# A change to a kernel

A Trainium2 kernel in raw Bass. Each change is traced through the code before it is run; then its result is given, and at the end why.

## The inputs

The reference program's inputs, by name, type and shape:

~~~text
x: float32 [8, 64, 2048]
ctx_4096: float32 [8, 1601, 2048]
L0_attn_w_q: float32 [2048, 4096]
L0_attn_w_k: float32 [2048, 1024]
L0_attn_w_v: float32 [2048, 1024]
L0_attn_w_o: float32 [4096, 2048]
L0_ffn_A_w: float32 [512, 2048]
L0_ffn_B_w: float32 [2048, 512]
L0_ffn_Wq_w: float32 [16, 2048]
L0_ffn_keys: float32 [64, 16]
~~~

## The kernel

This version passes the check below. Parts that the changes do not touch are left out, as marked.

~~~python
import concourse.bass as bass
from concourse import mybir
from contextlib import ExitStack
from dataclasses import dataclass
F32 = mybir.dt.float32
F32R = mybir.dt.float32r
I32 = mybir.dt.int32
ALU = mybir.AluOpType
ACT = mybir.ActivationFunctionType
AX = mybir.AxisListType
P = 128
B, LQ, D = 8, 64, 2048
LK = 1601
DC = D // P
NCOL = D // 512
EPS = 1e-5
ROWS = B * LQ
RT = ROWS // P
FREE_AT = 16512 + 384
DECODER_AT = FREE_AT + 4 * RT * D
# ... lines 21 to 24 left out
HALVES, SIDES = 2, 2
STAGES = HALVES * B
SQ = 32
UNIT = 13
UNITS = SIDES * STAGES
# ... lines 30 to 35 left out
SIDE_COLS = SQ * UNIT
PIECES = (0, 6, UNIT)
NPIECE = len(PIECES) - 1
EVENTS = NPIECE + 1
LEFT_BLOCK = UNIT - 1
QUADRANTS = P // SQ
WRAP = SQ * (QUADRANTS - 1)
LEFT_AT = COLS[1] + WRAP
QUEUE_QUADS = ((0, 1), (2, 3))
CHUNKS_ALL = DC * STAGES
# ... lines 46 to 53 left out
A_OPS, B_OPS = QUADRANTS, SIDES * QUADRANTS
BATCH_OPS = A_OPS + B_OPS
# ... lines 56 to 59 left out
def pieces_of(u):
    return range(NPIECE) if u % SIDES else range(NPIECE - 1, NPIECE)
# ... lines 62 to 73 left out
def piece_loads(u, g):
    n = 0
    for v in range(u % PLACES, u + 1, PLACES):
        n += sum(len(piece_runs(v, g, i)) for i in range(QUADRANTS) if g in pieces_of(v))
        n += g == NPIECE - 1 and has_left(v)
# ... lines 79 to 87 left out
def kernel_program(nc, x, ctx, w_q, w_k, w_v, w_o, a_w, b_w, wq_w, keys, out):
    x1 = nc.dram_tensor("x1_scratch", (ROWS, D), F32, kind="Internal").ap()
    x1_norm = nc.dram_tensor("x1_norm_scratch", ((RT - 1) * P, D), F32, kind="Internal").ap()
    stack = ExitStack()
    with stack:
        row_bn = stack.enter_context(nc.sbuf_tensor("row_bn", [P, RT, NCOL, 6], F32))
        ps = stack.enter_context(nc.psum_tensor("ps", [P, 8, 512], F32))
        ident = nc.alloc_sbuf_tensor_at("ident", [P, P], F32, offset=IDENT_AT)
        ident_ready = stack.enter_context(nc.semaphore("ident_ready"))
        rows = [nc.alloc_sbuf_tensor_at(f"rows{r}", [P, D], F32, offset=at) for r, at in enumerate(ROWS_HOME)]
        ahead = [nc.alloc_sbuf_tensor_at(f"ahead{r}", [P, D], F32, offset=at) for r, at in enumerate(AHEAD_HOME)]
        over, cross = cross_attention(nc, stack, x.rearrange("b q d -> (b q) d"), ctx, x1, x1_norm, ps, ident, ident_ready,
                                      rows, ahead, row_bn, FREE_AT, IDENT_AT)
        rest, first_load, first_split, first_masks, first_low = decoder(nc, stack, x1, w_q, w_k, w_v, w_o, a_w, b_w, wq_w, keys, ps, ident, ident_ready,
                                                rows, ahead, row_bn, DECODER_AT, over, out.rearrange("b q d -> (b q) d"))
        block = stack.enter_context(nc.Block())
        @block.sync
        def _(sp):
            cross[0](sp, first_load)
            rest[0](sp)
        @block.gpsimd
        def _(pool):
            make_identity(nc, pool, ident, ident_ready)
            first_masks(pool)
            cross[4](pool, first_low)
            rest[1](pool)
        @block.scalar
        def _(act):
            cross[1](act, first_split)
            rest[2](act)
        @block.vector
        def _(dve):
            cross[2](dve)
            rest[3](dve)
        @block.tensor
        def _(pe):
            cross[3](pe)
            rest[4](pe)
def make_identity(nc, pool, ident, sem):
    pool.memset(ident[:], 0.0).then_inc(sem, 1)
    pool.wait_ge(sem, 1)
    pool.affine_select(out=ident[:], in_=ident[:], compare_op=ALU.not_equal, fill=1.0, base=0,
                       pattern=[[-1, P]], channel_multiplier=1).then_inc(sem, 1)
def keep_busy(pe, out, ident, n):
    for _ in range(n):
        pe.transpose(out, ident[:], ident[:])
def rsqrt_steps(dve, w, var):
    yield dve.tensor_scalar(w[:, 1:2], var, EPS, None, ALU.add)
    yield dve.tensor_scalar(w[:, 2:3], w[:, 1:2], -0.5, None, ALU.mult)
    yield dve.tensor_scalar(w[:, 3:4].bitcast(I32), w[:, 1:2].bitcast(I32), 1, None, ALU.logical_shift_right)
    yield dve.tensor_scalar(w[:, 0:1].bitcast(I32), w[:, 3:4].bitcast(I32), -1, 0x5f3759df, ALU.mult, ALU.add)
    for _ in range(3):
        yield dve.tensor_scalar(w[:, 3:4], w[:, 0:1], w[:, 0:1], w[:, 2:3], ALU.mult, ALU.mult)
        yield dve.tensor_scalar(w[:, 0:1], w[:, 3:4], 1.5, w[:, 0:1], ALU.add, ALU.mult)
def cross_attention(nc, stack, x_rows, ctx, x1, x1_norm, ps, ident, ident_ready, x1_tiles, x1_ahead, row_bn,
                    raw_at, small_end):
    here = [raw_at]
    def sb(name, shape, dt=F32):
        size = 4
        for n in shape[1:]:
            size *= n
        t = nc.alloc_sbuf_tensor_at(name, shape, dt, offset=here[0])
        here[0] += (size + 31) // 32 * 32
        return t
    def sem(name):
        return stack.enter_context(nc.semaphore(name))
    raw = sb("xa_raw", [P, PLACES * UNIT, 512])
    x_even = sb("xa_x0", [P, D])
    xn = sb("xa_xn", [P, D])
    q_t = sb("xa_q_t", [P, DC, P])
    kt = sb("xa_kt", [P, KT_SLOTS, SIDES * SIDE_COLS])
    xs = [x_even, sb("xa_x1", [P, D])]
    e_t = sb("xa_e_t", [P, UNIT, P])
    acc = sb("xa_acc", [P, D])
    tmp = sb("xa_tmp", [P, TMP, 512])
    expo = sb("xa_expo", [P, 512])
    mx = sb("xa_mx", [P, 1])
    mx_other = sb("xa_mx_other", [P, 1])
    m = sb("xa_m", [P, HALVES])
    neg = sb("xa_neg", [P, HALVES])
    row_sum = sb("xa_row_sum", [P, HALVES])
    alpha = sb("xa_alpha", [P, 1])
    sums = sb("xa_sums", [P, 1])
    sums_other = sb("xa_sums_other", [P, 1])
    total = sb("xa_total", [P, 1])
    g_b = sb("xa_g_b", [P, 1])
    g_a = sb("xa_g_a", [P, 1])
# ... lines 175 to 185 stand in the diff
    kt_ready = sem("xa_kt_ready")
    kt_used = [sem(f"xa_kt_used{a}") for a in range(SIDES)]
    neg_ready = sem("xa_neg_ready")
    e_ready = sem("xa_e_ready")
    et_done = sem("xa_et_done")
    et_out = sem("xa_et_out")
    pv_done = [[sem(f"xa_pv_done{i}{h}") for h in range(SIDES)] for i in range(QUADRANTS)]
    pv_out = sem("xa_pv_out")
    alpha_ready = sem("xa_alpha_ready")
    g_ready = sem("xa_g_ready")
    own_added = sem("xa_own_added")
    tmp_in = sem("xa_tmp_in")
    pool_op = sem("xa_pool_op")
    finished = sem("xa_finished")
    out_ready = sem("xa_out_ready")
    out_norm = sem("xa_out_norm")
    x1_stored = sem("xa_x1_stored")
    norm_stored = sem("xa_norm_stored")
    ahead_in = [sem(f"xa_ahead_in{r}") for r in range(RT - 1)]
    sixth_in = sem("xa_sixth_in")
    chain = sem("xa_chain")
    def column(c):
        return slice(c * 512, (c + 1) * 512)
    def side(a):
        return slice(a * LQ, (a + 1) * LQ)
    def quadrant(i):
        return slice(i * SQ, (i + 1) * SQ)
    def own(b):
        return side(b % 2)
    def other(b):
        return side(1 - b % 2)
    def x_tile(b):
        return xs[b // 2 % 2]
    def s_bank(s):
        return ps[:, 4 + s % 2, :]
    def both(eng, n):
        for a in range(SIDES):
            eng.wait_ge(kt_used[a], n)
    def products(eng, s, g=EVENTS - 1):
        for i in range(QUADRANTS):
            for h in range(SIDES):
                eng.wait_ge(pv_done[i][h], EVENTS * s + g + 1)
    def tmp_no(b, k):
        return BATCH_OPS * b + k
    def tmp_slot(b, k):
        return tmp[own(b), tmp_no(b, k) % TMP, :]
    def column_of(k):
        return k if k < A_OPS else (k - A_OPS) // SIDES
    def part_of(b, k):
        return own(b) if k >= A_OPS and (k - A_OPS) % SIDES == 0 else other(b)
    def load_unit_piece(eng, queue, u, g):
        s, a = divmod(u, SIDES)
        b, x = divmod(s, HALVES)
        at = UNIT * place(u)
        for i in QUEUE_QUADS[queue]:
            for j0, j1 in piece_runs(u, g, i):
                k0 = KEY0[x] + a * COLS[x] + SQ * j0
                src = ctx[b, k0:k0 + SQ * (j1 - j0), i * 512:(i + 1) * 512].rearrange("(k c) n -> c k n", c=SQ)
                eng.dma_start(raw[quadrant(i), at + j0:at + j1, :], src).then_inc(raw_in[place(u)][g], 16)
        if queue == 0 and g == NPIECE - 1 and has_left(u):
            if u == 2:
                eng.wait_ge(left_clear, 1)
            left = ctx[b, LEFT_KEY, :].rearrange("(i n) -> i n", i=QUADRANTS)
            eng.dma_start(raw[0:P:SQ, at + LEFT_BLOCK, :], left).then_inc(raw_in[place(u)][g], 16)
    def cross_sync(sp, aside):
        def load_rows(t):
            sp.dma_start(xs[t % 2][:], x_rows[t * P:(t + 1) * P, :]).then_inc(x_in[t % 2], 16)
        load_rows(0)
        for u in range(PLACES):
            for g in pieces_of(u):
                load_unit_piece(sp, 0, u, g)
            if u == 2:
                load_rows(1)
        for s in range(STAGES - 1):
            if s >= 5 and (s - 5) % 4 == 0:
                t = (s - 5) // 4
                sp.wait_ge(out_norm, t + 1)
                sp.dma_start(x1_norm[t * P:(t + 1) * P, :], xs[t % 2][:]).then_inc(norm_stored, 16)
            for g in range(NPIECE):
                u = SIDES * s + PLACES
                if u < UNITS:
                    products(sp, s, g)
                    load_unit_piece(sp, 0, u, g)
                if g == 0 and s >= 4 and s % 4 == 0:
                    t = s // 4 - 1
                    sp.wait_ge(pool_op, BATCH_OPS * (2 * t + 2))
                    sp.dma_start(x1[t * P:(t + 1) * P, :], xs[t % 2][:]).then_inc(x1_stored, 16)
            if s >= 5 and (s - 5) % 4 == 0 and s < 10:
                sp.wait_ge(norm_stored, 16 * ((s - 5) // 4 + 1))
                load_rows((s - 5) // 4 + 2)
            if SIDES * s + 1 + PLACES < UNITS:
                products(sp, s)
                load_unit_piece(sp, 0, SIDES * s + 1 + PLACES, NPIECE - 1)
            if s == STAGES - 3:
                products(sp, s)
                aside(sp, 0)
        products(sp, STAGES - 2)
        sp.wait_ge(pool_op, BATCH_OPS * (B - 1))
        sp.dma_start(x1_tiles[RT - 1][0:LQ, :], xs[1][0:LQ, :]).then_inc(sixth_in, 16)
        sp.wait_ge(norm_stored, 16 * TILES_OUT)
        for r in range(2):
            sp.dma_start(x1_ahead[r][:], x1_norm[r * P:(r + 1) * P, :]).then_inc(ahead_in[r], 16)
        aside(sp, 1)
        both(sp, CHUNKS_ALL)
        sp.dma_start(x1_ahead[2][:], x1_norm[2 * P:3 * P, :]).then_inc(ahead_in[2], 16)
    def cross_scalar(act, aside):
        def normalize_rows(t):
            act.wait_ge(ln_ready, t + 1)
# ... lines 294 to 299 stand in the diff
                act.activation(q_t[:, 8 * k:8 * k + 8, own(b)], ps[:, Q_BANKS[k], :].rearrange("p (c q) -> p c q", q=LQ),
                               ACT.Copy).then_inc(q_out, 1)
        def exponentials(s):
            x, n = s % HALVES, COLS[s % HALVES]
            bank = s_bank(s)
            act.wait_ge(neg_ready, s + 1)
            act.activation(expo[:, 0:n], bank[:, 0:n], ACT.Exp, bias=neg[:, x:x + 1], accum_out=row_sum[:, x:x + 1])
            ins = act.activation(expo[:, n:n + WRAP], bank[:, 0:WRAP], ACT.Exp, bias=neg[:, x:x + 1])
            if x == 1:
                ins = act.activation(expo[0:LQ, LEFT_AT:LEFT_AT + 1], bank[0:LQ, n:n + 1], ACT.Exp, bias=neg[0:LQ, 1:2])
            ins.then_inc(e_ready, 1)
            if x == 1:
                act.activation(alpha[:], m[:, 0:1], ACT.Exp, bias=neg[:, 1:2]).then_inc(alpha_ready, 1)
        def probs_out(s):
            for g, js in enumerate(E_GROUPS):
                bank = s_bank(s) if E_BANKS[g] is None else ps[:, E_BANKS[g], :]
                act.wait_ge(et_done, len(E_GROUPS) * s + g + 1)
                act.activation(e_t[:, js.start:js.stop, :], bank[:, 0:P * len(js)].rearrange("p (j q) -> p j q", q=P),
                               ACT.Copy).then_inc(et_out, 1)
        def slot_free(n):
            if n >= TMP:
                act.wait_ge(pool_op, n - TMP + 1)
        def refill(s, g):
            u = SIDES * s + PLACES
            if u < UNITS:
                products(act, s, g)
                load_unit_piece(act, 1, u, g)
        def refill_whole(s):
            u = SIDES * s + 1 + PLACES
            if u < UNITS:
                products(act, s)
                load_unit_piece(act, 1, u, NPIECE - 1)
        def first_half_moved(b):
            for g in range(NPIECE):
                refill(HALVES * b + 1, g)
            act.wait_ge(g_ready, b + 1)
            for k in range(A_OPS):
                slot_free(tmp_no(b, k))
                act.activation(tmp_slot(b, k), acc[part_of(b, k), column(column_of(k))], ACT.Identity,
# ... lines 339 to 347 stand in the diff
                if x == 0:
                    act.activation(acc[:, column(i)], ps[:, i, :], ACT.Copy).then_inc(pv_out, 1)
                    continue
                for k in (A_OPS + 2 * i, A_OPS + 2 * i + 1):
                    slot_free(tmp_no(b, k))
                    act.activation(tmp_slot(b, k), ps[part_of(b, k), i, :], ACT.Identity,
                                   scale=g_b[part_of(b, k), :]).then_inc(tmp_in, 1)
        def last_moved():
            b = B - 1
            products(act, STAGES - 1)
            for i in range(QUADRANTS):
                if i < TMP:
                    slot_free(tmp_no(b, A_OPS + i))
                else:
                    act.wait_ge(finished, i - TMP + 1)
                act.activation(tmp_slot(b, A_OPS + i), ps[other(b), i, :], ACT.Identity,
                               scale=g_b[other(b), :]).then_inc(tmp_in, 1)
# ... lines 365 to 382 stand in the diff
                last_moved()
            if x == 0 and b + 1 < B:
                queries_out(b + 1)
            if s >= 4 and s % 4 == 0:
                t = s // 4 - 1
                act.wait_ge(out_ready, t + 1)
# ... lines 389 to 397 stand in the diff
            if b == B - 1:
                for n in range(2):
                    aside(pool, n)
            elif b == 0:
                pool.wait_ge(left_clear, 1)
            x = x_tile(b)
            for k in range(BATCH_OPS if b < B - 1 else A_OPS):
                i, n = column_of(k), tmp_no(b, k)
                if k < A_OPS:
                    pool.wait_ge(own_added, A_OPS * b + k + 1)
                pool.wait_ge(tmp_in, n + 1)
                if k == 0 and b:
                    pool.wait_ge(pool_op, n)
# ... lines 411 to 416 stand in the diff
            ins.then_inc(chain, 1)
            links[0] += 1
            dve.wait_ge(chain, links[0])
        def layernorm(t, ready):
            for c in range(NCOL):
                ins = dve.bn_stats(bn[:, c, :], xs[t % 2][:, column(c)])
            link(ins)
            link(dve.bn_aggr(mv[:], bn[:]))
# ... lines 425 to 439 stand in the diff
            us = [SIDES * s + a for a in range(SIDES)]
            if c == 0:
                for u in us:
                    for g in range(NPIECE):
                        dve.wait_ge(raw_in[place(u)][g], piece_loads(u, g))
            if n >= KT_SLOTS:
                both(dve, n - KT_SLOTS + 1)
            slot = kt[:, n % KT_SLOTS, :]
            part = slice(SQ * c, SQ * (c + 1))
            at = [UNIT * place(u) for u in us]
            if at[1] == at[0] + UNIT:
                k = UNIT + nb
                dve.transpose(slot[:, 0:SQ * k].rearrange("p (k r) -> p k r", r=SQ),
                              raw[:, at[0]:at[0] + k, part]).then_inc(kt_ready, 1)
                return
            for a, k in ((0, UNIT), (1, nb)):
                ins = dve.transpose(slot[:, a * SIDE_COLS:a * SIDE_COLS + SQ * k].rearrange("p (k r) -> p k r", r=SQ),
                                    raw[:, at[a]:at[a] + k, part])
            ins.then_inc(kt_ready, 1)
        def maxima(s):
            x, n = s % HALVES, COLS[s % HALVES]
            bank = s_bank(s)
            both(dve, DC * (s + 1))
            link(dve.tensor_reduce(mx[:], bank[:, 0:n], AX.X, ALU.max))
            if x == 1:
                link(dve.tensor_scalar(mx[0:LQ, :], bank[0:LQ, n:n + 1], mx[0:LQ, :], None, ALU.max))
            for a in range(SIDES):
                ins = dve.tensor_copy(mx_other[side(a), :], mx[side(1 - a), :])
            link(ins)
            if x == 0:
                link(dve.tensor_scalar(m[:, 0:1], mx[:], mx_other[:], None, ALU.max))
            else:
                link(dve.tensor_scalar(m[:, 1:2], mx[:], mx_other[:], m[:, 0:1], ALU.max, ALU.max))
            dve.tensor_scalar(neg[:, x:x + 1], m[:, x:x + 1], -1.0, None, ALU.mult).then_inc(neg_ready, 1)
        def totals(b):
            if b:
                dve.wait_ge(pool_op, BATCH_OPS * b)
            dve.wait_ge(e_ready, HALVES * b + 2)
            dve.wait_ge(alpha_ready, b + 1)
            link(dve.tensor_scalar(sums[:], row_sum[:, 0:1], alpha[:], row_sum[:, 1:2], ALU.mult, ALU.add))
            link(dve.tensor_scalar(sums[0:LQ, :], sums[0:LQ, :], expo[0:LQ, LEFT_AT:LEFT_AT + 1], None, ALU.add))
            for a in range(SIDES):
                ins = dve.tensor_copy(sums_other[side(a), :], sums[side(1 - a), :])
            link(ins)
            link(dve.tensor_scalar(total[:], sums[:], sums_other[:], None, ALU.add))
            link(dve.reciprocal(g_b[:], total[:]))
            dve.tensor_scalar(g_a[:], g_b[:], alpha[:], None, ALU.mult).then_inc(g_ready, 1)
            dve.wait_ge(g_ready, b + 1)
            dve.wait_ge(pv_out, QUADRANTS * (b + 1))
            o, x = own(b), x_tile(b)
            for i in range(A_OPS):
                dve.scalar_tensor_tensor(out=x[o, column(i)], in0=acc[o, column(i)], scalar=g_a[o, :],
                                         in1=x[o, column(i)], op0=ALU.mult, op1=ALU.add).then_inc(own_added, 1)
        def last_finish(i):
            o, x, rows = own(B - 1), x_tile(B - 1), x1_tiles[RT - 1]
            link(dve.scalar_tensor_tensor(out=rows[o, column(i)], in0=ps[o, i, :], scalar=g_b[o, :],
                                          in1=x[o, column(i)], op0=ALU.mult, op1=ALU.add))
            dve.wait_ge(tmp_in, tmp_no(B - 1, A_OPS + i) + 1)
            dve.tensor_tensor(rows[o, column(i)], rows[o, column(i)], tmp_slot(B - 1, A_OPS + i), ALU.add).then_inc(finished, 1)
            dve.wait_ge(finished, i + 1)
# ... lines 500 to 506 stand in the diff
                maxima(s)
# ... lines 508 to 517 stand in the diff
        products(dve, STAGES - 1)
        dve.wait_ge(pool_op, BATCH_OPS * (B - 1) + A_OPS)
        dve.wait_ge(sixth_in, 16)
        for i in range(NCOL):
            last_finish(i)
    def cross_tensor(pe):
        pe.wait_ge(ident_ready, 2)
        def queries(b):
            rows = own(b)
            pe.wait_ge(xn_ready, b // 2 + 1)
            for c in range(DC):
                k = c // 8
                if b and c % 8 == 0:
                    pe.wait_ge(et_out, len(E_GROUPS) * (HALVES * (b - 1)) + (2 if k == 0 else 4))
                out = ps[:, Q_BANKS[k], c % 8 * LQ:(c % 8 + 1) * LQ]
                ins = pe.transpose(out, xn[rows, c * P:(c + 1) * P], ident[rows, rows])
                if c % 8 == 7:
                    ins.then_inc(q_done, 1)
        def scores(n):
            s, c = divmod(n, DC)
            b, x = divmod(s, HALVES)
            if c == 0:
                if s >= 2:
                    pe.wait_ge(et_out, len(E_GROUPS) * (s - 2) + 3)
                    pe.wait_ge(e_ready, s - 1)
                if x == 0:
                    pe.wait_ge(q_out, 2 * (b + 1))
            pe.wait_ge(kt_ready, n + 1)
            slot = kt[:, n % KT_SLOTS, :]
            for a in range(SIDES):
                cols = COLS[x] + (x == 1 and a == 0)
                pe.matmul(s_bank(s)[side(a), 0:cols], q_t[:, c, own(b)], slot[:, a * SIDE_COLS:a * SIDE_COLS + cols],
                          start=c == 0, stop=c == DC - 1).then_inc(kt_used[a], 1)
        def probs_transposed(s):
            x = s % HALVES
            pe.wait_ge(e_ready, s + 1)
            for g, js in enumerate(E_GROUPS):
                bank = s_bank(s) if E_BANKS[g] is None else ps[:, E_BANKS[g], :]
                if g == 0:
                    pe.wait_ge(q_out, 2 * min(s // 2 + 1, B))
                    if s:
                        pe.wait_ge(et_out, len(E_GROUPS) * s)
                elif g == 3:
                    pe.wait_ge(et_out, len(E_GROUPS) * s + 1)
                for k, j in enumerate(js):
                    if x == 1 and j == LEFT_BLOCK:
                        src = expo[:, LEFT_AT:LEFT_AT + 1].to_broadcast([P, P])
                    else:
                        src = expo[:, SQ * j:SQ * j + P]
                    ins = pe.transpose(bank[:, k * P:(k + 1) * P], src, ident[:])
                ins.then_inc(et_done, 1)
        def bank_free(s, i):
            b, x = divmod(s, HALVES)
            if x == 0:
                pe.wait_ge(pv_out, QUADRANTS * b + i + 1)
            else:
                pe.wait_ge(tmp_in, tmp_no(b, A_OPS + 2 * i + 1) + 1)
        def values(s):
            x = s % HALVES
            items = PRODUCTS[x]
            seen = 0
            for r in range(0, len(items), SIDES):
                pair = items[r:r + SIDES]
                for _, j in pair:
                    if j // 4 >= seen:
                        pe.wait_ge(et_out, len(E_GROUPS) * s + j // 4 + 1)
                        seen = j // 4 + 1
                for i in range(QUADRANTS):
                    if r == 0 and s:
                        bank_free(s - 1, i)
                    for h, (a, j) in enumerate(pair):
                        left = x == 1 and a == 0 and j == LEFT_BLOCK
                        at = UNIT * place(SIDES * s + a) + (LEFT_BLOCK if left else (j + i) % BLOCKS[x])
                        rows = slice(i * SQ, i * SQ + (1 if left else SQ))
                        ins = pe.matmul(ps[side(h), i, :], e_t[rows, j, side(a)], raw[rows, at, :], start=r == 0,
                                        stop=r + SIDES + h >= len(items))
                        if r // SIDES in piece_rounds(h, x):
                            ins.then_inc(pv_done[i][h], 1)
        queries(0)
        for n in range(LEAD):
            scores(n)
        for s in range(STAGES):
# ... lines 600 to 603 left out
            if s % HALVES == 0 and s // HALVES + 1 < B:
# ... lines 605 to 607 left out
    over = Over([p for ps_i in pv_done for p in ps_i], EVENTS * STAGES, finished, ahead_in, x1_stored, last_done)
# ... lines 609 to 639 left out
HALF_D = D // 2
# ... lines 641 to 672 left out
def decoder(nc, stack, x1, w_q, w_k, w_v, w_o, a_w, b_w, wq_w, keys, ps, ident, ident_ready, rows, ahead, row_bn,
# ... lines 674 to 676 left out
    def sem(name):
        return stack.enter_context(nc.semaphore(name))
    h_hi = at("h_hi", [P, DC, ROWS], -8 * KIB, F32R)
    h_lo = at("h_lo", [P, DC, ROWS], 24 * KIB, F32R)
    raw = at("raw", [P, 2, D], 64 * KIB)
    w_hi = at("w_hi", [P, 2, D], 80 * KIB, F32R)
    w_lo = at("w_lo", [P, 2, D], 96 * KIB, F32R)
    normed = at("normed", [P, 2, D], 112 * KIB)
    q_t = at("sa_q_t", [P, B, HG, LQ], 128 * KIB)
# ... lines 686 to 702 left out
    def after(name, shape, dt=F32):
# ... lines 704 to 721 left out
    fourth_hi = at("wo_fourth_hi", [P, D], 128 * KIB, F32R)
    fourth_lo = at("wo_fourth_lo", [P, D], 136 * KIB, F32R)
    early_hi = at("ff_early_hi", [P, D], 120 * KIB, F32R)
    early_lo = at("ff_early_lo", [P, D], 144 * KIB, F32R)
    expand = at("ff_expand", [EXPERTS, ZC, P], 152 * KIB)
    wq_sb = at("ff_wq", [RD, D], 128 * KIB)
# ... lines 728 to 748 left out
    rows_in = sem("sa_rows_in")
# ... lines 750 to 791 left out
    ln_ready = sem("ff_ln_ready")
# ... lines 793 to 882 left out
    def first_split(act, n):
        act.wait_ge(w_in[n], 16)
        act.activation(w_hi[:, n, :], raw[:, 1, :], ACT.Copy).then_inc(w_hi_done, 1)
    def decoder_sync(sp):
# ... lines 887 to 890 left out
        def turn(g):
            n_proj, n_wo = kind(g)
            srcs = []
            for what in PROJ[:n_proj]:
                if what == "k":
                    srcs.append(w_k_v[:, :, bass.ds(g * HD, HD)])
                elif what == "v":
# ... lines 898 to 904 left out
            for n, src in enumerate(srcs):
# ... lines 906 to 909 left out
                elif n == 1:
                    sp.wait_ge(w_lo_done, done0(g))
                elif by_parts and n == load_no(g, EARLY_P):
                    sp.wait_ge(t_sums, 1 + TURN_SUMS * (g - 1) + 4)
                elif by_parts and n == load_no(g, EARLY_P + 1):
                    sp.wait_ge(w_lo_done, split_no(g, 0, PARTS - 1))
                elif by_parts and n >= wo_load(1):
# ... lines 917 to 932 left out
                if isinstance(g, int) and g == 0 and n == 4:
                    sp.wait_ge(nt_done, NORM_T)
                    sp.wait_ge(over.stored, 16 * TILES_OUT)
                    for r in range(RT - 1):
                        sp.dma_start(rows[r][:], x1[r * P:(r + 1) * P, :]).then_inc(rows_in, 16)
# ... lines 938 to 976 left out
    def decoder_gpsimd(pool):
# ... lines 978 to 980 left out
        def turn(g):
            def item(n, part=slice(0, D), more=0):
# ... lines 983 to 998 left out
            item(EARLY_P, slice(HALF_D, D))
# ... lines 1000 to 1031 left out
    def decoder_scalar(act):
        def split(g, n):
# ... lines 1034 to 1038 left out
            act.activation(w_hi[:, n % 2, :], raw[:, n % 2, :], ACT.Copy).then_inc(w_hi_done, 1)
        def next_split(g, n):
            act.wait_ge(w_in[n], 8 * item0(g + 1) + 16)
            act.wait_ge(wo_bank, banks0(g) + 2 * (WO_HALVES - 2 + 2 * n))
            act.activation(w_hi[:, n, :], raw[:, n, :], ACT.Copy).then_inc(w_hi_done, 1)
        def split_between(g):
            act.wait_ge(w_in[0], 8 * (item0(g) + load_no(g, EARLY_P)) + 16)
            for k, p in enumerate((3, 4)):
                act.wait_ge(wo_bank, banks0(g) + 2 * p + 2)
                part = slice(k * HALF_D, (k + 1) * HALF_D)
                act.activation(w_hi[:, 0, part], raw[:, 0, part], ACT.Copy).then_inc(w_hi_done, 1)
            act.wait_ge(w_in[1], 8 * (item0(g) + load_no(g, EARLY_P)) + 16)
            act.wait_ge(wo_bank, banks0(g) + 2 * PARTS)
            act.activation(w_hi[:, 1, :], raw[:, 1, :], ACT.Copy).then_inc(w_hi_done, 1)
        def split_half(g, j, p):
# ... lines 1054 to 1062 left out
            act.activation(half_slot(w_hi, p), half_source(p), ACT.Copy).then_inc(w_hi_done, 1)
        def first_high(n):
            q, r = FIRST_ORDER[n]
            act.wait_ge(nt_done, n + 1)
            act.activation(h_at(h_hi, q, r), quad(ps, first_bank(q, r)), ACT.Copy).then_inc(nt_hi, 1)
# ... lines 1068 to 1070 left out
        act.activation(normed[:, 1, 0:D // 2], rows[RT - 1][:, 0:D // 2], ACT.Identity, bias=shift[:, RT - 1:RT],
                       scale=rs_w[:, 0, RT - 1:RT]).then_inc(x1_norm_act, 1)
# ... lines 1073 to 1077 left out
        def probs_t(g):
            act.wait_ge(pt_done, g)
            act.activation(p_t[:], ps_p, ACT.Copy).then_inc(pt_out, 1)
        def heads_out(g, half):
            for b2 in range(2):
                act.wait_ge(pv_done, 4 * (g - 1) + 2 * half + b2 + 1)
                act.activation(o_rows(o_hi, half, b2), o_ps(b2), ACT.Copy).then_inc(o_hi_done, 1)
        def heads_copy(g, half):
            for b2 in range(2):
                act.wait_ge(pv_done, 4 * (g - 1) + 2 * half + b2 + 1)
                act.activation(o_fresh(half, b2), o_ps(b2 - 4 * half), ACT.Copy).then_inc(o_copied, 1)
        def heads_high(g):
            act.wait_ge(o_sums, 4 * g)
            act.activation(a_hi[:, 0:4, :, :], a_o[:], ACT.Copy).then_inc(a_hi_done, 1)
            act.activation(a_hi[:, 4:6, :, :], a_s[:], ACT.Copy).then_inc(a_hi_done, 1)
            act.activation(a_hi[:, 6:7, :, :], a_t[:], ACT.Copy).then_inc(a_hi_done, 1)
        def projections(g):
# ... lines 1095 to 1098 left out
            for n, what in enumerate(PROJ):
                act.wait_ge(proj_done, NP * g + n + 1)
                dst = {"k": k_t, "v": v_t}.get(what)
                dst = q_t[:, :, int(what[1]), :] if dst is None else dst[:].rearrange("p (b q) -> p b q", q=LQ)
                act.activation(dst, ps_mm[:, n % 2, :].rearrange("p (b q) -> p b q", q=LQ), ACT.Copy).then_inc(proj_out, 1)
# ... lines 1104 to 1110 left out
                if what == "q1":
                    act.wait_ge(vt_done, g + 1)
                    act.activation(v[:], quad(ps_o, 0), ACT.Copy).then_inc(v_out, 1)
                if not n_wo and what == "k":
                    act.wait_ge(wq_done, 1)
                    act.wait_ge(wq_zero, 1)
                    act.activation(wq_t[:, 0:DC * WQ_W].rearrange("p (c r) -> p c r", r=WQ_W)[:, :, 0:RD],
                                   ps_wq[:, 0:DC * RD].rearrange("p (c r) -> p c r", r=RD), ACT.Copy)
                    act.activation(keys_t[:], ps_wq[0:RD, DC * RD:DC * RD + EXPERTS], ACT.Copy).then_inc(wq_hi, 1)
# ... lines 1120 to 1122 left out
                elif by_parts and n + 2 >= EARLY_P:
# ... lines 1124 to 1145 left out
        act.activation(fourth_hi[:], normed[:, 1, :], ACT.Copy).then_inc(fourth_hi_done, 1)
# ... lines 1147 to 1150 left out
        act.activation(strip(h_hi), sixteen(raw[:, 1, :]), ACT.Copy).then_inc(w_hi_done, 1)
# ... lines 1152 to 1155 left out
        act.activation(w_hi[:, 1, :], normed[:, 0, :], ACT.Copy).then_inc(third_hi_done, 1)
        def evacuate(what, m, q):
            n = T_N[what, m, q]
            act.wait_ge(t_done, n + 1)
            if what == "h":
                act.activation(h_slot(h_hi, QUADS * m + q), quad(ps_t, n % T_BANKS), ACT.Copy).then_inc(hi_done, 1)
            else:
                act.activation(item_slot(m)[0][:, q * 512:(q + 1) * 512], ps_t[:, n % T_BANKS, :], ACT.Copy).then_inc(hi_done, 1)
        def z_high(a):
            act.wait_ge(z_gated, a + 1)
            act.activation(z_hi[:, a, :], z[:, a % 2, :], ACT.Copy).then_inc(z_hi_done, 1)
# ... lines 1167 to 1169 left out
        for r in range(RT):
            act.wait_ge(ln_ready, r + 1)
            if r:
                act.wait_ge(t_done, T_N["h", r - 1, 1] + 1)
            act.activation(normed[:, 0, 0:D // 2], rows[r][:, 0:D // 2], ACT.Identity, bias=shift[:, r:r + 1],
                           scale=rs_w[:, 0, r:r + 1]).then_inc(norm_act, 1)
# ... lines 1176 to 1180 left out
        act.activation(q_half[:], ps_r[WQ_LO:WQ_LO + RD, 0, :], ACT.Copy).then_inc(q_half_out, 1)
# ... lines 1182 to 1187 left out
        act.activation(gate_t[:], ps_r[0:EXPERTS, 2, :], ACT.Copy).then_inc(gt_out, 1)
        evacuate("w", 2, 2)
        for a in range(ZC):
            act.wait_ge(gx_done, a + 1)
            act.activation(gates[:, a, :], ps_r[:, a % 2, :], ACT.Copy).then_inc(gx_out, 1)
# ... lines 1193 to 1200 left out
    def decoder_vector(dve):
        links = [0]
        def link(ins):
            ins.then_inc(chain, 1)
            links[0] += 1
            dve.wait_ge(chain, links[0])
        for ins in row_rsqrt_steps(dve, row_bn, mv, rs_w, RT - 1):
            link(ins)
        dve.tensor_scalar(shift[:, RT - 1:RT], mv[:, RT - 1, 0:1], rs_w[:, 0, RT - 1:RT], -1.0,
                          ALU.mult, ALU.mult).then_inc(x1_ln_ready, 1)
        dve.tensor_scalar(normed[:, 1, D // 2:D], rows[RT - 1][:, D // 2:D], mv[:, RT - 1, 0:1], rs_w[:, 0, RT - 1:RT],
                          ALU.subtract, ALU.mult).then_inc(x1_norm_dve, 1)
# ... lines 1213 to 1220 left out
        def softmax_shift(g):
            here = base + SOFTMAX_LINKS * (g - 1)
            dve.wait_ge(s_done, g)
            dve.scalar_tensor_tensor(out=s_sb[:], in0=ps_s, scalar=SCALE,
                                     in1=mask[:].unsqueeze(1).to_broadcast([P, UNIT_SM, LQ]),
                                     op0=ALU.mult, op1=ALU.add).then_inc(chain, 1)
# ... lines 1227 to 1231 left out
        def softmax_scale(g):
            here = base + SOFTMAX_LINKS * (g - 1)
            dve.wait_ge(exp_done_sa, g)
            dve.tensor_reduce(s_sum[:], prob[:], AX.X, ALU.add).then_inc(chain, 1)
# ... lines 1236 to 1238 left out
            dve.tensor_tensor(prob[:], prob[:], s_inv[:].unsqueeze(2).to_broadcast([P, UNIT_SM, LQ]),
                              ALU.mult).then_inc(prob_ready, 1)
# ... lines 1241 to 1245 left out
        def add_rows(g, n, r, c):
            dve.wait_ge(wo_bank, TURN_BANKS * (LAST - 1) + NCOL * RT * (g - LAST) + n + 1)
            part = rows[r][:, c * 512:(c + 1) * 512]
            dve.tensor_tensor(part, part, ps_mm[:, n % 2, :], ALU.add).then_inc(wo_added, 1)
        def head_sums(g):
# ... lines 1251 to 1255 left out
            dve.tensor_tensor(s1, a21, a22, ALU.add).then_inc(o_sums, 1)
# ... lines 1257 to 1266 left out
        def weight_sum(g, j, p):
# ... lines 1268 to 1275 left out
            elif p == 3:
                dve.wait_ge(t_sums, sum_no(g, j, 2))
                dve.tensor_tensor(t2, t3, b11, ALU.add).then_inc(t_sums, 1)
            elif p == 4:
# ... lines 1280 to 1284 left out
        def add_part(g, i, r2):
# ... lines 1286 to 1292 left out
            dve.tensor_tensor(part, part, ps[:, BANKS[j][BANK_OF[p]] + r2, :], ALU.add).then_inc(wo_added, 1)
        def turn(g):
            if isinstance(g, int) and g == 0:
# ... lines 1296 to 1302 left out
                dve.wait_ge(rows_in, 16 * (RT - 1))
# ... lines 1304 to 1338 left out
        def layernorm(r):
            for ins in row_rsqrt_steps(dve, row_bn, mv, rs_w, r):
                link(ins)
            dve.tensor_scalar(shift[:, r:r + 1], mv[:, r, 0:1], rs_w[:, 0, r:r + 1], -1.0,
                              ALU.mult, ALU.mult).then_inc(ln_ready, 1)
            if r:
                dve.wait_ge(t_done, T_N["h", r - 1, 3] + 1)
            dve.tensor_scalar(normed[:, 0, D // 2:D], rows[r][:, D // 2:D], mv[:, r, 0:1], rs_w[:, 0, r:r + 1],
                              ALU.subtract, ALU.mult).then_inc(norm_dve, 1)
        def gate_z(a):
# ... lines 1349 to 1352 left out
            dve.tensor_tensor(z[:, a % 2, :], ps_mm[:, a % 2, :], gates[:, a, :], ALU.mult).then_inc(z_gated, 1)
# ... lines 1354 to 1357 left out
        for r in range(RT):
            for i, c in enumerate(ENDING_WO):
# ... lines 1360 to 1362 left out
                ins = dve.bn_stats(row_bn[:, r, c, :], rows[r][:, c * 512:(c + 1) * 512])
                if r == 0:
                    evacuate("w", 0, i)
                elif i in (1, 2):
                    evacuate("h", r - 1, 2 * i - 2)
                    evacuate("h", r - 1, 2 * i - 1)
            link(ins)
            layernorm(r)
# ... lines 1371 to 1375 left out
        dve.tensor_tensor(qr_t[:], ps_r[0:RD, 0, :], q_half[:], ALU.add).then_inc(q_ready, 1)
# ... lines 1377 to 1397 left out
        link(dve.tensor_tensor(chosen[:], chosen[:], expo[:], ALU.mult))
        link(dve.tensor_reduce(g_sum[:], chosen[:], AX.X, ALU.add))
        link(dve.reciprocal(g_inv[:], g_sum[:]))
        dve.tensor_tensor(gate[:], chosen[:], g_inv[:].unsqueeze(2).to_broadcast([P, RT, EXPERTS]),
                          ALU.mult).then_inc(gate_ready, 1)
# ... lines 1403 to 1412 left out
        for c in range(NCOL):
            for r in range(RT):
# ... lines 1415 to 1417 left out
                dve.tensor_tensor(part, part, ps_mm[:, n % 2, :], ALU.add).then_inc(o_added, 1)
                if ZC + c + 1 < ITEMS:
                    evacuate("w", ZC + c + 1, r)
    def decoder_tensor(pe):
        def first_quad(q, r):
# ... lines 1423 to 1426 left out
            elif (q, r) == (1, RT - 1):
                pe.wait_ge(nt_lo, 1)
            elif q > 1:
# ... lines 1430 to 1444 left out
        def project(g, n):
# ... lines 1446 to 1451 left out
            elif n >= 2:
# ... lines 1453 to 1495 left out
        def values_transpose(g):
# ... lines 1497 to 1499 left out
            elif not isinstance(g, int):
# ... lines 1501 to 1504 left out
        def times_w_o_part(g, i, r2):
# ... lines 1506 to 1522 left out
            for k in range(2):
# ... lines 1524 to 1527 left out
                ins = pe.matmul(out, st_lo, hi[:, wc], start=False, stop=k == 1, skip_group_check=True)
            ins.then_inc(wo_bank, 1)
# ... lines 1530 to 1594 left out
        def t_slot(what, m, q):
# ... lines 1596 to 1603 left out
            elif q == 0:
# ... lines 1605 to 1613 left out
        def ending_w_o(r, i, c):
# ... lines 1615 to 1623 left out
            for h in range(HG):
# ... lines 1625 to 1628 left out
                elif c == 3:
# ... lines 1630 to 1632 left out
                ins = three_products(pe, ps_mm[:, n % 2, :], o_hi[:, h, col], o_lo[:, h, col],
                                     *mov, h == 0, h == HG - 1)
            ins.then_inc(wo_bank, 1)
        for r in range(RT):
            for i, c in enumerate(ENDING_WO):
# ... lines 1638 to 1640 left out
                elif i in (1, 2):
# ... lines 1642 to 1684 left out
        def down(a):
            if a >= 2:
                pe.wait_ge(z_gated, a - 1)
            for q in range(4):
# ... lines 1689 to 1693 left out
                elif q < 3:
# ... lines 1695 to 1727 left out
def kernel(**inputs):
# ... lines 1729 to 1737 left out
    args.append(nc.dram_tensor("out_x", (B, LQ, D), F32, kind="ExternalOutput").ap())
# ... lines 1739 to 1741 left out
~~~

## The check

Each version is built for the chip and then run in the instruction-level simulator with its race detector on. The run must end, and the outputs must be finite and agree with the reference within bounds. A version can fail by a data race, a semaphore race, a deadlock, NaN or inf, wrong values, a read of memory that it has not written, or a refusal by the build. The simulator fills memory that was never written with NaN and refuses most reads of bytes that still belong to an earlier tile.

## Change 1, to the kernel above

~~~diff
--- before.py
+++ after.py
@@ -175,11 +175,14 @@
     bn = sb("xa_bn", [P, NCOL, 6])
     mv = sb("xa_mv", [P, 2])
     rs = sb("xa_rs", [P, 5])
+    st = sb("xa_st", [P, 3])
     assert here[0] <= small_end
     raw_in = [[sem(f"xa_raw_in{p}{g}") for g in range(NPIECE)] for p in range(PLACES)]
     left_clear = sem("xa_left_clear")
     x_in = [sem(f"xa_x_in{n}") for n in range(2)]
     ln_ready = sem("xa_ln_ready")
+    stats = sem("xa_stats")
+    rs_chain = sem("xa_rs_chain")
     xn_ready = sem("xa_xn_ready")
     q_done = sem("xa_q_done")
     q_out = sem("xa_q_out")
@@ -294,6 +297,13 @@
             act.activation(xn[:].rearrange("p (c i r) -> p i c r", i=QUADRANTS, r=SQ),
                            xs[t % 2][:].rearrange("p (i c r) -> p i c r", i=QUADRANTS, r=SQ), ACT.Identity,
                            bias=rs[:, 4:5], scale=rs[:, 0:1]).then_inc(xn_ready, 1)
+        def sum_rows(t, junk):
+            act.activation(junk[:], xs[t % 2][:], ACT.Identity, accum_out=st[:, 0:1]).then_inc(stats, 1)
+        def squares_rows(t, junk, n):
+            act.wait_ge(stats, 3 * n + 1)
+            act.activation(st[:, 1:2], st[:, 0:1], ACT.Copy, scale=-1.0 / D).then_inc(stats, 1)
+            act.wait_ge(stats, 3 * n + 2)
+            act.activation(junk[:], xs[t % 2][:], ACT.Square, bias=st[:, 1:2], accum_out=st[:, 2:3]).then_inc(stats, 1)
         def queries_out(b):
             for k in range(2):
                 act.wait_ge(q_done, 2 * b + k + 1)
@@ -339,9 +349,6 @@
                                scale=g_a[part_of(b, k), :]).then_inc(tmp_in, 1)
         def evacuate(s):
             b, x = divmod(s, HALVES)
-            if x == 0:
-                for g in range(NPIECE):
-                    refill(s, g)
             refill_whole(s)
             products(act, s)
             for i in range(QUADRANTS):
@@ -365,18 +372,30 @@
         for u in range(PLACES):
             for g in pieces_of(u):
                 load_unit_piece(act, 1, u, g)
-        normalize_rows(0)
-        queries_out(0)
+            if u == 1:
+                normalize_rows(0)
+            elif u == 2:
+                queries_out(0)
         for s in range(STAGES):
             b, x = divmod(s, HALVES)
             exponentials(s)
             probs_out(s)
             if x == 1:
                 first_half_moved(b)
+            else:
+                refill(s, 0)
+                if s >= 4 and s % 4 == 0:
+                    act.wait_ge(pool_op, BATCH_OPS * (s // 2))
+                    act.wait_ge(own_added, A_OPS * (s // 2))
+                    sum_rows(s // 4 - 1, acc)
+                    refill(s, 1)
+                    squares_rows(s // 4 - 1, acc, s // 2 - 1)
+                else:
+                    if s % 4 == 2 and s < STAGES - 2:
+                        normalize_rows(s // 4 + 1)
+                    refill(s, 1)
             if s == STAGES - 2:
                 aside(act, 0)
-            if s % 4 == 2 and s < STAGES - 2:
-                normalize_rows(s // 4 + 1)
             if s < STAGES - 1:
                 evacuate(s)
             else:
@@ -389,9 +408,32 @@
                 act.wait_ge(x1_stored, 16 * (t + 1))
                 act.activation(xs[t % 2][:], xs[t % 2][:], ACT.Identity, bias=rs[:, 4:5],
                                scale=rs[:, 0:1]).then_inc(out_norm, 1)
+            if s % 4 == 1 and s < STAGES - 4:
+                t = s // 4 + 1
+                act.wait_ge(x_in[t % 2], 16 * (t // 2 + 1))
+                if t > 1:
+                    act.wait_ge(out_norm, t - 1)
+                sum_rows(t, xn)
+                squares_rows(t, xn, s // 2)
             if s == STAGES - 2:
                 aside(act, 1)
     def cross_gpsimd(pool, aside):
+        steps = [0]
+        def step(ins):
+            ins.then_inc(rs_chain, 1)
+            steps[0] += 1
+            pool.wait_ge(rs_chain, steps[0])
+        def deviation(n, ready):
+            pool.wait_ge(stats, 3 * n + 3)
+            step(pool.tensor_scalar(rs[:, 1:2], st[:, 2:3], 1.0 / D, EPS, ALU.mult, ALU.add))
+            step(pool.tensor_scalar(rs[:, 2:3], rs[:, 1:2], -0.5, None, ALU.mult))
+            step(pool.tensor_scalar(rs[:, 3:4].bitcast(I32), rs[:, 1:2].bitcast(I32), 1, None, ALU.logical_shift_right))
+            step(pool.tensor_scalar(rs[:, 0:1].bitcast(I32), rs[:, 3:4].bitcast(I32), -1, 0x5f3759df, ALU.mult, ALU.add))
+            for _ in range(3):
+                step(pool.tensor_scalar(rs[:, 3:4], rs[:, 0:1], rs[:, 0:1], rs[:, 2:3], ALU.mult, ALU.mult))
+                step(pool.tensor_scalar(rs[:, 0:1], rs[:, 3:4], 1.5, rs[:, 0:1], ALU.add, ALU.mult))
+            pool.tensor_scalar(rs[:, 4:5], st[:, 1:2], rs[:, 0:1], None, ALU.mult).then_inc(ready, 1)
+            pool.wait_ge(ready, 1 + n // 2 + (ready is ln_ready))
         at = UNIT * place(2) + LEFT_BLOCK
         pool.memset(raw[:, at, :], 0.0).then_inc(left_clear, 1)
         for b in range(B):
@@ -411,6 +453,14 @@
                 elif k >= A_OPS:
                     pool.wait_ge(pool_op, n if (k - A_OPS) % SIDES else tmp_no(b, i) + 1)
                 pool.tensor_tensor(x[own(b), column(i)], x[own(b), column(i)], tmp_slot(b, k), ALU.add).then_inc(pool_op, 1)
+            if b < B - 2:
+                pool.wait_ge(pool_op, BATCH_OPS * (b + 1))
+                if b % 2 == 0:
+                    pool.wait_ge(out_norm if b else xn_ready, b // 2 if b else 1)
+                    deviation(b, ln_ready)
+                else:
+                    pool.wait_ge(xn_ready, b // 2 + 2)
+                    deviation(b, out_ready)
     def cross_vector(dve):
         links = [0]
         def link(ins):
@@ -425,15 +475,6 @@
             for ins in rsqrt_steps(dve, rs, mv[:, 1:2]):
                 link(ins)
             dve.tensor_scalar(rs[:, 4:5], mv[:, 0:1], rs[:, 0:1], -1.0, ALU.mult, ALU.mult).then_inc(ready, 1)
-        def rows_in(t):
-            dve.wait_ge(x_in[t % 2], 16 * (t // 2 + 1))
-            if t:
-                dve.wait_ge(out_norm if t > 1 else xn_ready, t - 1 if t > 1 else 1)
-            layernorm(t, ln_ready)
-        def rows_out(t):
-            dve.wait_ge(pool_op, BATCH_OPS * (2 * t + 2))
-            dve.wait_ge(xn_ready, t + 2)
-            layernorm(t, out_ready)
         def transpose_chunk(n):
             s, c = divmod(n, DC)
             x, nb = s % HALVES, BLOCKS[s % HALVES]
@@ -500,7 +541,8 @@
             ins = dve.bn_stats(row_bn[:, RT - 1, i, :], rows[:, column(i)])
             if i == NCOL - 1:
                 link(ins)
-        rows_in(0)
+        dve.wait_ge(x_in[0], 16)
+        layernorm(0, ln_ready)
         for n in range(CHUNKS_ALL + KT_SLOTS):
             s = n // DC - 1
             if s >= 0 and n % DC == KT_SLOTS - 1:
@@ -508,10 +550,6 @@
             if s >= 0 and n % DC == LEAD + KT_SLOTS:
                 if s % 2:
                     totals(s // 2)
-                if s % 4 == 2 and s < STAGES - 2:
-                    rows_in(s // 4 + 1)
-                if s >= 4 and s % 4 == 0:
-                    rows_out(s // 4 - 1)
             if n < CHUNKS_ALL:
                 transpose_chunk(n)
         totals(B - 1)
~~~

### Trace

1. Hunks in order.
- Hunk 1: adds `st` [P, 3] and the semaphores `stats` and `rs_chain`.
- Hunk 2: adds ACT helpers `sum_rows` and `squares_rows`, which read `xs`, write a junk tile and write `st`.
- Hunk 3: drops both x==0 refills from `evacuate`.
- Hunk 4: moves `normalize_rows(0)` and `queries_out(0)` into the ACT load loop, and puts refills, output statistics and `normalize_rows` before `evacuate`.
- Hunk 5: adds input statistics at s%4==1 with junk `xn`, and Pool `step` and `deviation`, which write `rs`.
- Hunk 6: calls `deviation(b)` on Pool for b < 6.
- Hunks 7 to 9: remove DVE `rows_in` and `rows_out`; only `layernorm(0, ln_ready)` stays on DVE.

2. Space. `st` is 12 bytes, padded to 32. `KT_SLOTS`, `TMP`, `PLACES` and `IDENT_AT` are left out, so the total cannot be formed. Growth is one 32-byte slot under the assert.

3. Do the ACT and Pool numberings of n agree? ACT with STAGES = 16:
- s=1: t=1, n=0.
- s=4: t=0 out, n=1.
- s=5: t=2, n=2.
- s=8: t=1 out, n=3.
- s=9: t=3, n=4.
- s=12: t=2 out, n=5.
- s=13 is excluded by `s < STAGES - 4`.

Pool: b = 0, 2, 4 serve inputs 1, 2, 3 and b = 1, 3, 5 serve outputs 0, 1, 2. They match. Each n adds three to `stats`, all from ACT, so Pool's wait of 3n+3 runs 3, 6, ..., 18.

4. `ln_ready` now has two incrementing engines. DVE adds one at the start; Pool's first add follows `xn_ready` >= 1, which `normalize_rows(0)` gives after it waited `ln_ready` 1. Pool's closing waits `1 + n // 2 + (ready is ln_ready)` give 2, 3, 4 for n = 0, 2, 4 and, for `out_ready`, 1, 2, 3. ACT waits t+1 in both cases. No value can be met by a different increment.

5. Can `rs` be overwritten while ACT reads it?
- b=0 waits xn_ready 1.
- b=1 waits xn_ready 2, so normalize 1 is done.
- b=2 waits out_norm 1.
- b=3 waits xn_ready 3.
- b=4 waits out_norm 2.
- b=5 waits xn_ready 4.

Each is exactly the previous reader of `rs`. DVE's write of `rs` ended before xn_ready 1.

6. Can `st` be overwritten while Pool reads it? For n=0, Pool reads `st[:, 1:2]` last, then raises `ln_ready` to 2; ACT waits that in `normalize_rows(1)` at s=2, before n=1 at s=4. For n=1, ACT waits `out_ready` 1 at the end of s=4, before n=2 at s=5. The pattern repeats to n=5. Inside ACT, `stats` 3n+1 and 3n+2 cover the sum read by Copy and the mean read by Square, the read-after-write that in-order issue alone would not cover.

7. Junk `xn` at s=1: is PE still transposing from it? `queries(1)` reads the odd half. ACT ran `queries_out(1)` at s=0, which waits `q_done` 3 and 4, the last transposes of that tile. At s=5, `queries_out(3)` ran at s=4; at s=9, `queries_out(5)` at s=8. `normalize_rows` then rewrites the tile before `xn_ready` rises.

8. Junk `acc` at s=4. Its readers are ACT's `first_half_moved(1)` and DVE's `own_added` loop. ACT waits `pool_op` >= 24 and `own_added` >= 8, which covers both (BATCH_OPS = 12, A_OPS = 4). Afterwards `evacuate(4)` writes `acc` with no explicit wait on the Square. The Trainium skill's TensorE page gives ScalarE a strict FIFO queue, and both writes are ScalarE's. The Square's junk values are read by nobody, and DVE reads `acc` only after `pv_out` from the later copies.

9. Is `xs` ordered now that DVE no longer waits `x_in` for t > 0? `totals(2)` first writes xs[1]; it waits `e_ready` 6, from ACT at s=5, after ACT waited `x_in[1]` 16 at s=1. `totals(4)` waits e_ready 10, from ACT s=9, after x_in[0] 32 at s=5. `totals(6)` waits 14, after x_in[1] 32 at s=9. Pool follows `own_added` or `tmp_in`. Output statistics read xs[t % 2] after `pool_op` for both batches (24, 48, 72), before the in-place normalization and the reload.

10. Deadlock, around s=4 and s=5. ACT at s=4 waits pool_op 24. Pool reaches it if `deviation(0)` ended, needing only stats 3 from the end of s=1; that needs x_in[1], which SP issues after u==2. `deviation(1)` needs stats 6, which ACT gives at s=4 before it waits out_ready 1. ACT at the end of s=5 waits x_in[0] 32; SP needs out_norm 1, products(5, 0) and products(5, 1), and the store. ACT already waited products(5) in `evacuate`. At s=8, pool_op 48 needs `deviation(2)`, with stats 9 from s=5 and out_norm 1. At s=12, pool_op 72 needs `deviation(4)`, with stats 15 from s=9 and out_norm 2. No cycle.

11. Start-up. ACT stalls in the load loop on `ln_ready` 1 and `q_done` 2. DVE needs only x_in[0], issued first by SP, and PE needs ident and xn. `PLACES` is at least 3, since `place(2)`'s left block is loaded at u==2. No dependency on the later ACT loads appears.

12. Refills. For even s both `refill` calls are still made once, each load after `products(act, s, g)`. At s=14 the calls now precede `aside(act, 0)`; PE's stage 14 does not wait on that aside in the printed lines.

13. Arithmetic. `st1` = -sum/D; Square with that bias sums (x - mean)^2; `rs1` = that/D + EPS; three Newton steps match `rsqrt_steps`; `rs4` = -mean * rsqrt. `accum_out` overwrites, since `row_sum` is reused without a clear.

14. Legality. Pool operands are all SBUF. The GPSIMD page says ordinary elementwise work is fp32, so the int seed is rounded, as on DVE, and Newton corrects it. Is `logical_shift_right` on int32 allowed on Pool? The Trainium skill does not say; nothing printed shows such an op on Pool. Copy with an immediate scale fits func(scale*in+bias). This point stays open.

15. Forecast. Every counted wait closes. The riskiest new access is the `acc` junk write at s=4, closed by `act.wait_ge(own_added, A_OPS * (s // 2))` with the `pool_op` wait. The remaining doubt is a build refusal of the 32-bit shift on Pool, which no line or page establishes. A pass is forecast with moderate confidence.

Verdict before the run: it passes the check (chance of passing: 62 in 100).

### Result

The version was refused by the build.

~~~text
AssertionError: tensor_scalar on nc.gpsimd: op0=logical_shift_right and op1=bypass must each be one of bypass, add, subtract, mult, max, min, is_equal, is_gt, is_ge, is_le, is_lt, the Pool engine's TENSOR_SCALAR op set (neuron-cc: NCC_IXCG966 "Instruction engine check failed (Pool)"; a bit-vector op pair is a Vector-engine-only form there, NCC_IBIR766). not_equal and the bit-vector ops run on nc.vector.tensor_scalar; divide, pow, mod and abs_max on neither engine's tensor_scalar
  line 108, in kernel_program: @block.gpsimd
  line 112, in _: cross[4](pool, first_low)
  line 460, in cross_gpsimd: deviation(b, ln_ready)
  line 430, in deviation: step(pool.tensor_scalar(rs[:, 3:4].bitcast(I32), rs[:, 1:2].bitcast(I32), 1, None, ALU.logical_shift_right))
~~~

## Trying a fix

Steps 14 and 15 named this refusal as the open risk. The message confirms it: line 430's `op0=logical_shift_right` is outside Pool's listed set, reached from `deviation(b, ln_ready)` at line 460. The repair needs the same seed from a converting copy, `mult` and `add`, still on Pool.

~~~diff
--- before.py
+++ after.py
@@ -428,6 +428,6 @@
             step(pool.tensor_scalar(rs[:, 1:2], st[:, 2:3], 1.0 / D, EPS, ALU.mult, ALU.add))
             step(pool.tensor_scalar(rs[:, 2:3], rs[:, 1:2], -0.5, None, ALU.mult))
-            step(pool.tensor_scalar(rs[:, 3:4].bitcast(I32), rs[:, 1:2].bitcast(I32), 1, None, ALU.logical_shift_right))
-            step(pool.tensor_scalar(rs[:, 0:1].bitcast(I32), rs[:, 3:4].bitcast(I32), -1, 0x5f3759df, ALU.mult, ALU.add))
+            step(pool.tensor_copy(rs[:, 3:4], rs[:, 1:2].bitcast(I32)))
+            step(pool.tensor_scalar(rs[:, 0:1].bitcast(I32), rs[:, 3:4], -0.5, float(0x5f3759df), ALU.mult, ALU.add))
             for _ in range(3):
                 step(pool.tensor_scalar(rs[:, 3:4], rs[:, 0:1], rs[:, 0:1], rs[:, 2:3], ALU.mult, ALU.mult))
~~~

The copy converts the bit pattern to an fp32 number; `-0.5` and `add` then give the seed apart from rounding, and three Newton steps remain. Two `step` calls replace two, so counts and space stay. The new risk is integer conversion on Pool. Faults the refusal hid are the larger risk: the unwaited rewrite of `acc` after the Square, or a cycle through stage 2's `refill(s, 0)` and left-out PE lines. A pass is likelier than not. Chance of passing: 76 in 100.

The patched version failed with a data race.

~~~text
RaceCondition: Single-core race (core 0)
WRITE(xa_acc_64) without proper synchronization with prior op WRITE(xa_acc_64) which is Activation instruction #136, but this WRITE is only synchronized with Activation instructions through #135.
Prior Instruction I-1766 : ACT Activation wait:S[xa_stats]>=5 out=[dt.float32@xa_acc_64_set:[[2048, 128], [1, 2048]], dt.float32@xa_st_81_set+2:[[3, 128], [1, 1]]] in=[dt.float32@xa_x0_58_set:[[2048, 128], [1, 2048]], dt.float32@xa_st_81_set+1:[[3, 128], [1, 1]], 1, 0] func=ActivationFunctionType.Square  update:S[xa_stats]++1
Current Instruction I-1785 : ACT Activation wait:S[xa_pv_done31]>=15 out=[dt.float32@xa_acc_64_set:[[2048, 128], [1, 512]]] in=[dt.float32@ps_set:[[4096, 128], [1, 512]], 0, 1, 0] func=ActivationFunctionType.Copy  update:S[xa_pv_out]++1
~~~

### A second try, on top of the first

The run shows that the first fault is gone: the build accepts the seed, and a fault that the refusal hid now shows. Prior I-1766 is the Square of `squares_rows(0, acc, 1)` at s=4: its wait is `stats` >= 3*1+2 = 5. Current I-1785 is `evacuate(4)`'s Copy into `acc` column 0; its wait of 15 is EVENTS*4+2+1. ACT is synchronized only through #135, one short of Square #136. The change's choice of `acc` as junk set this off, and step 8's reliance on queue order missed it. The repair must make ACT wait for the Square's own increment, 3*(s//2) = 6, 12, 18, before `evacuate`. `xn` as junk needs none: `normalize_rows` waits `ln_ready`, raised after Pool waited for that increment.

~~~diff
--- before.py
+++ after.py
@@ -391,4 +391,5 @@
                     refill(s, 1)
                     squares_rows(s // 4 - 1, acc, s // 2 - 1)
+                    act.wait_ge(stats, 3 * (s // 2))
                 else:
                     if s % 4 == 2 and s < STAGES - 2:
~~~

At s=4, 8 and 12 the new wait counts the third increment of n=1, 3 and 5, all by ACT's own earlier instructions, so it closes the overwrite of `acc` and can add no cycle. Counts and space are unchanged. Rewrites of `st` are covered by `ln_ready` or `out_ready`. What remains is a fault after stage 4, chiefly the last batches with their left-out decoder lines, or values off through the seed's conversion. Chance of passing: 84 in 100.

The patched version passed the check.

The run confirms that Pool's copy, `mult` and `add` seed meets the value bounds and that no race on `acc` remains; it was not run on a chip. The two patches together cure both faults. ACT now waits before `refill_whole(s)` and `products(act, s)`, although only the copies into `acc` need the wait. Stage 2 showed no cycle, a risk that the first try's forecast guessed from left-out PE lines.

## Why change 1 failed

The rule that decides the refusal comes from the build's message: Pool's `tensor_scalar` takes a short list of arithmetic and comparison operations, and bit-vector ones run on Vector. Before the change the shift ran on `dve` through `rsqrt_steps`. The second rule comes from the race report: off TensorE, whose matmuls complete in program order, a rewrite of the same bytes must be ordered by waits, direct or through another engine, or by an explicit drain, after the earlier write's completion, even on one engine. Earlier, `acc` received no junk writes.

On a chip. The build refuses this version, so no program exists and nothing reaches a chip.

The trace in hindsight. Step 14 asked the right question, "Is `logical_shift_right` on int32 allowed on Pool?", and left it open. Step 15 named a build refusal of the shift as the remaining doubt, and still gave a pass 62 in 100. The printed code showed a warning: the only earlier use of the shift in the printed lines is on `dve`. The Trainium skill's page on DVE scalar operands describes logical shifts in Vector's raw-bit mode, while its GPSIMD page says that the ordinary elementwise path computes in fp32. The message supplies the list of operations.

Step 8 was also too quick. It closed the reuse of `acc` between the junk Square and the copies in `evacuate` with ScalarE's strict FIFO queue. Queue order does not stand in for a wait or an explicit drain after the earlier write's completion, and the failing version has no wait on that Square's increment before the copies. Step 15 repeated the error when it called that access closed by the `own_added` and `pool_op` waits, which cover only what comes before the junk write. The first try's run stopped on exactly this pair of writes, and the patched version adds `act.wait_ge(stats, 3 * (s // 2))` after the Square.

To carry over. When elementwise steps move from Vector to Pool, check each operation code against Pool's own set for that instruction, bit-vector operations such as shifts first, even where operands and shapes stay the same. When a live tile is borrowed for junk output, find the wait between the junk write and the tile's next write, on the same engine too.
